# First version of a hand-synchronised two-layer graph kernel: Chebyshev convolution with residual layernorm, then graph attention with residual layernorm, pipelined over batch pairs

A Trainium2 kernel in raw Bass, reviewed for correctness before it was run.

## The reference

~~~python
import numpy as np
import jax
import jax.numpy as jnp
def _softmax(x, axis=-1):
    return jax.nn.softmax(x, axis=axis)
def _gelu(x):
    return jax.nn.gelu(x, approximate=True)
def _silu(x):
    return jax.nn.silu(x)
def _sigmoid(x):
    return jax.nn.sigmoid(x)
def _layernorm(x, axis=-1, eps=1e-05):
    m = jnp.mean(x, axis=axis, keepdims=True)
    v = jnp.var(x, axis=axis, keepdims=True)
    return (x - m) / jnp.sqrt(v + eps)
def _scatter_add(tgt, idx, src, axis=0):
    return tgt.at[idx].add(src)
def _segment_sum(src, seg, n):
    return jax.ops.segment_sum(src, seg, n)
kernel_name = 'mk_adj_resnorm_d2_adj_r2_614c04'
def setup_inputs(seed: int=0):
    np.random.seed(seed)
    _w = jnp.asarray
    def _rec_inputs():
        import jax
        import jax.numpy as jnp
        _gk = jax.random.key(seed)
        x = 7.22e-05 + 1 * jax.random.normal(jax.random.fold_in(_gk, 1), (8, 1024, 128), jnp.float32)
        _a = jax.random.bernoulli(jax.random.fold_in(_gk, 2), 0.00195312, (1024, 1024))
        _a = jnp.logical_or(_a, jnp.swapaxes(_a, -1, -2))
        _a = jnp.logical_or(_a, jnp.eye(1024, dtype=bool))
        _af = _a.astype(jnp.float32)
        _af = _af * jax.random.uniform(jax.random.fold_in(_gk, 3), (1024, 1024), jnp.float32, 0.05, 0.000976562)
        adj = _af
        return (x, adj)
    x, adj = _rec_inputs()
    def _L0_gnn_setup():
        import jax, jax.numpy as jnp
        import numpy as np
        B, N, F_IN, F_OUT, ORDERS = (32, 1024, 128, 128, 2)
        NUM_MATRICES = 2 * ORDERS + 1
        def _cheb_hops(x0, A, orders):
            hops = []
            x1 = jnp.einsum('bnf,nw->bwf', x0, A)
            hops.append(x1)
            xk_1, xk_2 = (x1, x0)
            for _ in range(2, orders + 1):
                x2 = 2.0 * jnp.einsum('bnf,nw->bwf', xk_1, A) - xk_2
                hops.append(x2)
                xk_1, xk_2 = (x2, xk_1)
            return hops
        key = jax.random.key(seed)
        k1, k2, k3, k4, k5 = jax.random.split(key, 5)
        X = jax.random.normal(k1, (B, N, F_IN), dtype=jnp.float32)
        A1 = jax.random.uniform(k2, (N, N), dtype=jnp.float32) * (2.0 / N)
        A2 = jax.random.uniform(k3, (N, N), dtype=jnp.float32) * (2.0 / N)
        stdv = 1.0 / np.sqrt(F_OUT)
        Theta1 = jax.random.uniform(k4, (F_IN * NUM_MATRICES, F_OUT), dtype=jnp.float32, minval=-stdv, maxval=stdv)
        bias = jax.random.uniform(k5, (F_OUT,), dtype=jnp.float32, minval=-stdv, maxval=stdv)
        return {'X': X, 'A1': A1, 'A2': A2, 'Theta1': Theta1, 'bias': bias}
    _L0_gnn_all = _L0_gnn_setup()
    _L0_gnn_in = {k: v for k, v in _L0_gnn_all.items() if k in ('Theta1', 'bias')}
    del _L0_gnn_all
    def _L1_gnn_setup():
        import jax, jax.numpy as jnp
        import numpy as np
        _NEG_INF = -1000000000.0
        ALPHA = 0.2
        key = jax.random.key(seed)
        k0, k1, k2, k3, k4 = jax.random.split(key, 5)
        B, N, F_IN, F_OUT = (8, 1024, 128, 128)
        x = jax.random.normal(k0, (B, N, F_IN), dtype=jnp.float32)
        adj = (jax.random.uniform(k1, (N, N)) < 0.02).astype(jnp.float32)
        W = jax.random.normal(k2, (F_IN, F_OUT), dtype=jnp.float32) * (1.0 / np.sqrt(F_IN))
        bound = float(np.sqrt(6.0 / (F_OUT + 1)))
        a_src = jax.random.uniform(k3, (F_OUT, 1), minval=-bound, maxval=bound, dtype=jnp.float32)
        a_dst = jax.random.uniform(k4, (F_OUT, 1), minval=-bound, maxval=bound, dtype=jnp.float32)
        return {'x': x, 'adj': adj, 'W': W, 'a_src': a_src, 'a_dst': a_dst}
    _L1_gnn_all = _L1_gnn_setup()
    _L1_gnn_in = {k: v for k, v in _L1_gnn_all.items() if k in ('W', 'a_src', 'a_dst')}
    del _L1_gnn_all
    return {'x': x, 'adj': adj, 'L0_gnn_Theta1': _L0_gnn_in['Theta1'], 'L0_gnn_bias': _L0_gnn_in['bias'], 'L1_gnn_W': _L1_gnn_in['W'], 'L1_gnn_a_src': _L1_gnn_in['a_src'], 'L1_gnn_a_dst': _L1_gnn_in['a_dst']}
def reference(x, adj, L0_gnn_Theta1, L0_gnn_bias, L1_gnn_W, L1_gnn_a_src, L1_gnn_a_dst):
    import jax
    import jax.numpy as jnp
    def _L0_gnn_ref(X, A1, A2, Theta1, bias):
        import jax, jax.numpy as jnp
        import numpy as np
        B, N, F_IN, F_OUT, ORDERS = (32, 1024, 128, 128, 2)
        NUM_MATRICES = 2 * ORDERS + 1
        def _cheb_hops(x0, A, orders):
            hops = []
            x1 = jnp.einsum('bnf,nw->bwf', x0, A)
            hops.append(x1)
            xk_1, xk_2 = (x1, x0)
            for _ in range(2, orders + 1):
                x2 = 2.0 * jnp.einsum('bnf,nw->bwf', xk_1, A) - xk_2
                hops.append(x2)
                xk_1, xk_2 = (x2, xk_1)
            return hops
        xs = [X] + _cheb_hops(X, A1, ORDERS) + _cheb_hops(X, A2, ORDERS)
        x = jnp.stack(xs, axis=2)
        b, n = (X.shape[0], X.shape[1])
        x = x.reshape(b, n, -1)
        out = jax.nn.relu(x @ Theta1 + bias)
        return out
    def _L1_gnn_ref(x, adj, W, a_src, a_dst):
        import jax, jax.numpy as jnp
        import numpy as np
        _NEG_INF = -1000000000.0
        ALPHA = 0.2
        h = jnp.einsum('bnf,fo->bno', x, W)
        N = h.shape[1]
        e_src = (h @ a_src)[..., 0]
        e_dst = (h @ a_dst)[..., 0]
        e = jax.nn.leaky_relu(e_src[:, :, None] + e_dst[:, None, :], negative_slope=ALPHA)
        adj_loops = jnp.clip(adj + jnp.eye(N, dtype=adj.dtype), 0.0, None)
        e = jnp.where(adj_loops[None, :, :] == 0, _NEG_INF, e)
        attn = jax.nn.softmax(e, axis=-1)
        attn = jnp.nan_to_num(attn, nan=0.0, posinf=0.0, neginf=0.0)
        h_prime = jnp.einsum('bij,bjo->bio', attn, h)
        return jax.nn.elu(h_prime)
    x = _layernorm(x + _L0_gnn_ref(x, adj, adj, L0_gnn_Theta1, L0_gnn_bias), axis=-1)
    x = _layernorm(x + _L1_gnn_ref(x, adj, L1_gnn_W, L1_gnn_a_src, L1_gnn_a_dst), axis=-1)
    return x
_drawn_inputs = setup_inputs
def setup_inputs(seed=0):
    import zlib
    import numpy as np
    out = dict(_drawn_inputs(seed))
    spreads = {}
    factors = {}
    for name, (base, spread) in spreads.items():
        noise = np.random.default_rng([zlib.crc32(name.encode()), seed]).standard_normal(out[name].shape)
        drawn = base * np.exp(spread * noise) if base else spread * noise
        out[name] = jnp.asarray(drawn.astype(out[name].dtype))
    for name, factor in factors.items():
        out[name] = (out[name] * factor).astype(out[name].dtype)
    return out
~~~

## The kernel

A first version; none has passed the check yet.

The kernel runs both layers on one core, two batch items at a time, with layer 0 of pair t overlapped with layer 1 of pair t-1 through `passes`. Adjacency and hop operands are split into a float32r high part and a residual low part, so each hop takes three float32r products per block instead of full fp32 matmuls. Attention is computed transposed: the ScalarE and VectorE build `max(s+d, 0.2(s+d)) - m` tiles in an eight-slot ring, and TensorE multiplies them with an `haug` matrix whose ones column yields the row sums. All ordering is explicit, through per-purpose semaphores and a `Signal` class that computes the level for each pass and index.

~~~python
from contextlib import ExitStack
import concourse.bass as bass
from concourse import mybir
F32, F32R, BF16, U8 = mybir.dt.float32, mybir.dt.float32r, mybir.dt.bfloat16, mybir.dt.uint8
ALU = mybir.AluOpType
ACT = mybir.ActivationFunctionType
P = 128
B, N, F = 8, 1024, 128
K = N // P
PAIR = 2
GROUPS = B // PAIR
SLOTS = 2 * K
STEPS = PAIR * K
RING = 8
HB, MB = 2, 3
BANK = 512
HW = F + 3
PVW = F + 1
PV_PER_BANK = BANK // PVW
PV_BANKS = -(-K // PV_PER_BANK)
ALPHA, EPS, MASKED = 0.2, 1e-5, -1e30
XT_TILE, D_TILE, JUNK_TILE = 3, 5, 7
MAXES = {0: (0, range(0, 2)), 1: (0, range(2, 4)), 2: (0, range(4, 6)), 3: (0, range(6, 8)),
         4: (1, range(0, 4)), 5: (1, range(4, 8))}
STEPS_IN = {5: [0], 6: [1, 2], 7: [3, 4], 8: [5, 6], 9: [7], 10: [8], 11: [9, 10],
            12: [11, 12], 13: [13], 14: [14], 15: [15]}
EPI_SLOT = 10
class Signal:
    def __init__(self, sem, per, first, unit=1):
        self.sem, self.per, self.first, self.unit = sem, per, first, unit
    def level(self, t, i):
        return (t - self.first) * (self.per * self.unit) + (i + 1) * self.unit
def wait(eng, signal, t, i):
    eng.wait_ge(signal.sem, signal.level(t, i))
def chebyshev_then_attention(nc, x, xt, adj, adjt, theta, bias, w, wt, a_src, a_dst, ident_in, out):
    with ExitStack() as ctx:
        def sb(name, shape, dt=F32):
            return ctx.enter_context(nc.sbuf_tensor(name, shape, dt))
        def sem(name):
            return ctx.enter_context(nc.semaphore(name))
        a_hi = sb("a_hi", [P, K, N], F32R)
        a_lo = sb("a_lo", [P, K, N], F32R)
        neg = sb("neg", [P, K, N], BF16)
        mask_t = sb("mask_t", [P, K, N], U8)
        y_hi = sb("y_hi", [P, K, PAIR * F], F32R)
        y_lo = sb("y_lo", [P, K, PAIR * F], F32R)
        z_hi = sb("z_hi", [P, K, PAIR * F], F32R)
        z_lo = sb("z_lo", [P, K, PAIR * F], F32R)
        xt_sb = sb("xt_sb", [P, K, PAIR, P])
        xn = sb("xn", [P, PAIR, K, F])
        xres = sb("xres", [P, PAIR, K, F])
        haug = sb("haug", [P, PAIR, K, HW])
        rows_ab = sb("rows_ab", [P, PAIR, 2, N])
        ring = sb("ring", [P, RING, N])
        ident = sb("ident", [P, P])
        t24 = sb("t24", [P, F])
        t13 = sb("t13", [P, F])
        t0 = sb("t0", [P, F])
        w_aug = sb("w_aug", [P, F + 2])
        ones = sb("ones", [P, P], F32R)
        bias_r = sb("bias_r", [P, PAIR * F], F32R)
        minus_half = sb("minus_half", [P, 2 * K])
        stats1 = sb("stats1", [P, PAIR, 6])
        mv1 = sb("mv1", [P, K, PAIR, 2])
        rstd1 = sb("rstd1", [P, K, PAIR])
        stats2 = sb("stats2", [P, K, 6])
        mv2 = sb("mv2", [P, K, 2])
        rstd2 = sb("rstd2", [P, K])
        d_col = sb("d_col", [P, PAIR, K])
        d02 = sb("d02", [P, PAIR, K])
        dmax = sb("dmax", [P, K])
        logit = sb("logit", [P, K])
        m_col = sb("m_col", [P, K])
        ab_col = sb("ab_col", [P, PAIR, 2, K])
        rsum = sb("rsum", [P, PAIR, K])
        hop_ps = ctx.enter_context(nc.psum_tensor("hop_ps", [P, HB, BANK], F32))
        misc_ps = ctx.enter_context(nc.psum_tensor("misc_ps", [P, MB, BANK], F32))
        pv_ps = ctx.enter_context(nc.psum_tensor("pv_ps", [P, PV_BANKS, BANK], F32))
        d_row = nc.dram_tensor("d_row", [PAIR, P, K], F32, kind="Internal").ap()
        ab_row = nc.dram_tensor("ab_row", [PAIR, P, 2, K], F32, kind="Internal").ap()
        consts_in, theta_in = sem("consts_in"), sem("theta_in")
        a_in = [sem(f"a_in{k}") for k in range(K)]
        at_in = [sem(f"at_in{k}") for k in range(K)]
        a_hi_done, a_lo_done, neg_done, mask_done = sem("a_hi_done"), sem("a_lo_done"), sem("neg_done"), sem("mask_done")
        theta_done, wa_mm, w_done, half_done, bias_done, dve_setup = (
            sem("theta_done"), sem("wa_mm"), sem("w_done"), sem("half_done"), sem("bias_done"), sem("dve_setup"))
        xt_in = [Signal(sem(f"xt_in{c}"), 1, 0, 16) for c in range(K)]
        x_in = Signal(sem("x_in"), 1, 0, 16)
        y_mm, y_hi_done, y_lo_done = (Signal(sem(s), K, 0) for s in ("y_mm", "y_hi_done", "y_lo_done"))
        hop_mm = Signal(sem("hop_mm"), SLOTS, 0)
        z_hi_done, z_lo_done = (Signal(sem(s), K, 0) for s in ("z_hi_done", "z_lo_done"))
        x1_done, bn1_done, mv1_done, eps1_done, rstd1_done, xn_done = (
            Signal(sem(s), K, 0) for s in ("x1_done", "bn1_done", "mv1_done", "eps1_done", "rstd1_done", "xn_done"))
        tr_mm, xt_ev, h_mm, h_ev = (Signal(sem(s), K, 1) for s in ("tr_mm", "xt_ev", "h_mm", "h_ev"))
        xres_in = Signal(sem("xres_in"), PAIR, 1, 16)
        d_ready, ab_ready = (Signal(sem(s), PAIR, 1) for s in ("d_ready", "ab_ready"))
        d_out, ab_out = (Signal(sem(s), PAIR, 1, 16) for s in ("d_out", "ab_out"))
        d_in = [Signal(sem(f"d_in{b}"), 1, 1, 16) for b in range(PAIR)]
        ab_in = [Signal(sem(f"ab_in{b}"), 1, 1, 16) for b in range(PAIR)]
        max_done, logit_done, m_done = Signal(sem("max_done"), STEPS, 1), Signal(sem("logit_done"), PAIR, 1), Signal(sem("m_done"), PAIR, 1)
        t2_done, z_done, exp_done, p_done, pv_mm = (
            Signal(sem(s), STEPS, 1) for s in ("t2_done", "z_done", "exp_done", "p_done", "pv_mm"))
        rsum_done, elu_done, w_sum, y_done, bn2_done, mv2_done, eps2_done, rstd2_done, out_done = (
            Signal(sem(s), PAIR, 1) for s in
            ("rsum_done", "elu_done", "w_sum", "y_done", "bn2_done", "mv2_done", "eps2_done", "rstd2_done", "out_done"))
        out_stored = Signal(sem("out_stored"), PAIR, 1, 16)
        def passes(eng, one_pass):
            one_pass(0, True, False)
            with eng.Fori(1, GROUPS) as t:
                one_pass(t, True, True)
            one_pass(GROUPS, False, True)
        def misc_free(eng, t, pos, layer0_only):
            prev = pos - MB
            if prev < 0:
                wait(eng, y_lo_done, t - 1, prev + K)
            elif prev < K:
                wait(eng, xt_ev, t, prev)
            elif prev < 2 * K:
                if not layer0_only:
                    wait(eng, h_ev, t, prev - K)
            else:
                wait(eng, y_lo_done, t, prev - 2 * K)
        block = ctx.enter_context(nc.Block())
        @block.sync
        def _(sp):
            for dst, src in ((ident[:], ident_in), (w_aug[:, 0:F], w),
                             (z_hi[:, 0, 0:P].bitcast(F32), wt)) if False else ((ident[:], ident_in), (w_aug[:, 0:F], w)):
                sp.dma_start(dst, src).then_inc(consts_in, 16)
            sp.dma_start(xres[:, 1, 0, :], wt).then_inc(consts_in, 16)
            sp.dma_start(xres[:, 1, 1, 0:1], a_src).then_inc(consts_in, 16)
            sp.dma_start(xres[:, 1, 1, 1:2], a_dst).then_inc(consts_in, 16)
            sp.dma_start(xres[0:1, 1, 2, :], bias).then_inc(consts_in, 16)
            sp.dma_start(xres[1:2, 1, 2, :], bias).then_inc(consts_in, 16)
            for k in range(1, K, 2):
                sp.dma_start(ring[:, k, :], adj[:, k, :]).then_inc(a_in[k], 16)
            sp.dma_start(xn[:], x[0]).then_inc(x_in.sem, 16)
            for k in range(K):
                sp.wait_ge(a_hi_done, k + 1)
                sp.wait_ge(a_lo_done, k + 1)
                sp.wait_ge(neg_done, k + 1)
                sp.dma_start(ring[:, k, :], adjt[:, k, :]).then_inc(at_in[k], 16)
            def one_pass(t, layer0, layer1):
                if not layer1:
                    return
                for b in range(PAIR):
                    wait(sp, d_ready, t, b)
                    sp.dma_start(d_row[b], d_col[:, b, :]).then_inc(d_out.sem, 16)
                    wait(sp, d_out, t, b)
                    sp.dma_start(ring[:, D_TILE + b, :],
                                 d_row[b].rearrange("(o p) k -> o (p k)", o=1).broadcast_to([P, N])).then_inc(d_in[b].sem, 16)
                for b in range(PAIR):
                    wait(sp, ab_ready, t, b)
                    sp.dma_start(ab_row[b], ab_col[:, b]).then_inc(ab_out.sem, 16)
                    wait(sp, ab_out, t, b)
                    sp.dma_start(rows_ab[:, b].rearrange("p a n -> p (a n)"),
                                 ab_row[b].rearrange("(o p) a k -> o (p a k)", o=1).broadcast_to([P, 2 * N])
                                 ).then_inc(ab_in[b].sem, 16)
            passes(sp, one_pass)
        @block.gpsimd
        def _(pool):
            nc.gpsimd.memset(minus_half[:], -0.5).then_inc(half_done, 1)
            pool.wait_ge(half_done, 1)
            def rstd1_of(t, c):
                wait(pool, mv1_done, t, c)
                nc.gpsimd.tensor_scalar(rstd1[:, c, :], mv1[:, c, :, 1], EPS, 1.0, ALU.add, ALU.mult).then_inc(eps1_done.sem, 1)
                wait(pool, eps1_done, t, c)
                nc.gpsimd.tensor_tensor(rstd1[:, c, :], rstd1[:, c, :], minus_half[:, 0:PAIR], ALU.pow).then_inc(rstd1_done.sem, 1)
            def rstd2_of(t, b):
                wait(pool, mv2_done, t, b)
                nc.gpsimd.tensor_scalar(rstd2[:], mv2[:, :, 1], EPS, 1.0, ALU.add, ALU.mult).then_inc(eps2_done.sem, 1)
                wait(pool, eps2_done, t, b)
                nc.gpsimd.tensor_tensor(rstd2[:], rstd2[:], minus_half[:, 0:K], ALU.pow).then_inc(rstd2_done.sem, 1)
            def store(t, b):
                wait(pool, out_done, t, b)
                pool.dma_start(out[t - 1][:, b], xres[:, b]).then_inc(out_stored.sem, 16)
                wait(pool, out_stored, t, b)
            def one_pass(t, layer0, layer1):
                if layer1:
                    wait(pool, xn_done, t - 1, K - 1)
                    for b in range(PAIR):
                        pool.dma_start(xres[:, b], xn[:, b]).then_inc(xres_in.sem, 16)
                    wait(pool, xres_in, t, PAIR - 1)
                    if layer0:
                        wait(pool, tr_mm, t, K - 1)
                        pool.dma_start(xn[:], x[t]).then_inc(x_in.sem, 16)
                for slot in range(SLOTS):
                    if layer0 and slot >= K:
                        rstd1_of(t, slot - K)
                    if layer1 and slot == EPI_SLOT:
                        rstd2_of(t, 0)
                    if layer1 and slot == EPI_SLOT + 1:
                        store(t, 0)
                if layer1:
                    rstd2_of(t, 1)
                    store(t, 1)
            passes(pool, one_pass)
        @block.scalar
        def _(act):
            act.dma_start(xres[:, 0, 0:5, :], theta).then_inc(theta_in, 16)
            for c in range(K):
                act.dma_start(xt_sb[:, c], xt[0][:, c]).then_inc(xt_in[c].sem, 16)
            for k in range(0, K, 2):
                act.dma_start(ring[:, k, :], adj[:, k, :]).then_inc(a_in[k], 16)
            act.wait_ge(wa_mm, 1)
            nc.scalar.copy(w_aug[:, F:F + 2], misc_ps[:, 0, 0:2]).then_inc(w_done, 1)
            def copy_y_hi(t, c):
                wait(act, y_mm, t, c)
                if not (isinstance(t, int) and t == 0):
                    wait(act, hop_mm, t - 1, K - 1)
                nc.scalar.copy(y_hi[:, c, :], misc_ps[:, (2 * K + c) % MB, 0:PAIR * F]).then_inc(y_hi_done.sem, 1)
            def copy_z_hi(t, c):
                wait(act, hop_mm, t, c)
                if not (isinstance(t, int) and t == 0):
                    wait(act, hop_mm, t - 1, SLOTS - 1)
                nc.scalar.copy(z_hi[:, c, :], hop_ps[:, c % HB, 0:PAIR * F]).then_inc(z_hi_done.sem, 1)
            def second_branch(t, s):
                b, k = divmod(s, K)
                if k == 0:
                    wait(act, ab_in[b], t, 0)
                if s == 0:
                    wait(act, max_done, t, STEPS - 1)
                if s >= RING:
                    wait(act, pv_mm, t, s - RING)
                nc.scalar.activation(ring[:, s % RING, :].rearrange("p (k q) -> p k q", k=K),
                                     rows_ab[:, b].rearrange("p (q a k) -> p a k q", a=2, k=K)[:, 1] if False else
                                     rows_ab[:, b].rearrange("p a n -> p (a n)").rearrange("p (q a k) -> p a k q", a=2, k=K)[:, 1],
                                     ACT.Identity, bias=d02[:, b, k:k + 1], scale=1.0).then_inc(t2_done.sem, 1)
            def exp(t, s):
                wait(act, z_done, t, s)
                nc.scalar.activation(ring[:, s % RING, :], ring[:, s % RING, :], ACT.Exp).then_inc(exp_done.sem, 1)
            def elu_parts(t, b):
                wait(act, rsum_done, t, b)
                flat = rows_ab[:, b]
                for i in range(K):
                    src = pv_ps[:, i // PV_PER_BANK, (i % PV_PER_BANK) * PVW + 1:(i % PV_PER_BANK + 1) * PVW]
                    nc.scalar.activation(flat[:, 0, i * F:(i + 1) * F], src, ACT.Relu, scale=rsum[:, b, i:i + 1])
                    last = nc.scalar.activation(flat[:, 1, i * F:(i + 1) * F], src, ACT.Exp, scale=rsum[:, b, i:i + 1])
                last.then_inc(elu_done.sem, 1)
            def one_pass(t, layer0, layer1):
                if layer0 and layer1:
                    for c in range(K):
                        wait(act, hop_mm, t - 1, K + c)
                        act.dma_start(xt_sb[:, c], xt[t][:, c]).then_inc(xt_in[c].sem, 16)
                if layer1:
                    for c in range(K):
                        wait(act, tr_mm, t, c)
                        nc.scalar.copy(ring[:, XT_TILE:XT_TILE + PAIR, c * P:(c + 1) * P],
                                       misc_ps[:, c % MB, 0:PAIR * P].rearrange("p (b q) -> p b q", b=PAIR)
                                       ).then_inc(xt_ev.sem, 1)
                    for i in range(K):
                        b, half = divmod(i, K // 2)
                        wait(act, h_mm, t, i)
                        nc.scalar.copy(haug[:, b, 2 * half:2 * half + 2, 1:HW],
                                       misc_ps[:, (K + i) % MB, :].rearrange("p (e n) -> p e n", e=2)[:, :, 0:F + 2]
                                       ).then_inc(h_ev.sem, 1)
                if layer0:
                    for c in range(K):
                        copy_y_hi(t, c)
                for slot in range(SLOTS):
                    if layer1:
                        for s in STEPS_IN.get(slot, []):
                            if s == 0:
                                second_branch(t, 0)
                            if s + 1 < STEPS and s != K - 1:
                                second_branch(t, s + 1)
                            if s == K:
                                pass
                            exp(t, s)
                            if s == K - 1:
                                second_branch(t, K)
                        if slot == EPI_SLOT:
                            elu_parts(t, 0)
                    if layer0 and slot < K:
                        copy_z_hi(t, slot)
                if layer1:
                    elu_parts(t, 1)
            passes(act, one_pass)
        @block.tensor
        def _(pe):
            pe.wait_ge(consts_in, 16 * 7)
            nc.tensor.matmul(misc_ps[:, 0, 0:2], xres[:, 1, 0, :], xres[:, 1, 1, 0:2], start=True, stop=True).then_inc(wa_mm, 1)
            pe.wait_ge(theta_done, 3)
            pe.wait_ge(w_done, 1)
            def transpose_x(t, c):
                wait(pe, xn_done, t - 1, c)
                misc_free(pe, t, c, False)
                for b in range(PAIR):
                    mm = nc.tensor.transpose(misc_ps[:, c % MB, b * P:(b + 1) * P], xn[:, b, c, :], ident[:])
                mm.then_inc(tr_mm.sem, 1)
            def project_h(t, i):
                b, half = divmod(i, K // 2)
                wait(pe, xt_ev, t, 2 * half + 1)
                misc_free(pe, t, K + i, False)
                for e in range(2):
                    k = 2 * half + e
                    mm = nc.tensor.matmul(misc_ps[:, (K + i) % MB, e * 256:e * 256 + F + 2],
                                          ring[:, XT_TILE + b, k * P:(k + 1) * P], w_aug[:], start=True, stop=True)
                mm.then_inc(h_mm.sem, 1)
            def project_y(t, c, layer1):
                pos = 2 * K + c
                wait(pe, xt_in[c], t, 0)
                if layer1 or c >= MB:
                    misc_free(pe, t, pos, not layer1)
                for b in range(PAIR):
                    mm = nc.tensor.matmul(misc_ps[:, pos % MB, b * F:(b + 1) * F], xt_sb[:, c, b, :], t24[:],
                                          start=True, stop=True)
                mm.then_inc(y_mm.sem, 1)
            def hop(t, slot):
                second, c = divmod(slot, K)
                hi, lo = (z_hi, z_lo) if second else (y_hi, y_lo)
                th = t0 if second else t13
                if c == 0:
                    wait(pe, z_lo_done if second else y_lo_done, t, K - 1)
                prev = slot - HB
                if prev >= K:
                    wait(pe, x1_done, t, prev - K)
                elif prev >= 0:
                    wait(pe, z_lo_done, t, prev)
                elif not (isinstance(t, int) and t == 0):
                    wait(pe, x1_done, t - 1, prev + K)
                dst = hop_ps[:, slot % HB, 0:PAIR * F]
                for k in range(K):
                    if isinstance(t, int) and slot == 0:
                        pe.wait_ge(a_lo_done, k + 1)
                        pe.wait_ge(a_hi_done, k + 1)
                    for n, (sta, mov) in enumerate(((a_hi, hi), (a_hi, lo), (a_lo, hi))):
                        nc.tensor.matmul(dst, sta[:, k, c * P:(c + 1) * P], mov[:, k, :],
                                         start=(k == 0 and n == 0), stop=False)
                if second:
                    nc.tensor.matmul(dst, ones[:], bias_r[:], start=False, stop=False)
                for b in range(PAIR):
                    mm = nc.tensor.matmul(dst[:, b * F:(b + 1) * F], xt_sb[:, c, b, :], th[:],
                                          start=False, stop=(b == PAIR - 1), skip_group_check=True)
                mm.then_inc(hop_mm.sem, 1)
            def pv(t, s):
                b, k = divmod(s, K)
                wait(pe, p_done, t, s)
                if s == K:
                    wait(pe, elu_done, t, 0)
                for i in range(K):
                    bank, at = divmod(i, PV_PER_BANK)
                    mm = nc.tensor.matmul(pv_ps[:, bank, at * PVW:(at + 1) * PVW],
                                          ring[:, s % RING, i * P:(i + 1) * P], haug[:, b, k, 0:PVW],
                                          start=(k == 0 and at == 0), stop=(k == K - 1), skip_group_check=True)
                mm.then_inc(pv_mm.sem, 1)
            def one_pass(t, layer0, layer1):
                if layer1:
                    for c in range(K):
                        transpose_x(t, c)
                    for i in range(K):
                        project_h(t, i)
                if layer0:
                    for c in range(K):
                        project_y(t, c, layer1)
                for slot in range(SLOTS):
                    if layer0:
                        hop(t, slot)
                    if layer1:
                        for s in STEPS_IN.get(slot - 1, []):
                            pv(t, s)
                if layer1:
                    for s in STEPS_IN[SLOTS - 1]:
                        pv(t, s)
            passes(pe, one_pass)
        @block.vector
        def _(dve):
            v = nc.vector
            chain = [0]
            def link(ins):
                chain[0] += 1
                ins.then_inc(dve_setup, 1)
                dve.wait_ge(dve_setup, chain[0])
            dve.wait_ge(theta_in, 16)
            th = xres[:, 0]
            link(v.tensor_tensor(t24[:], th[:, 2, :], th[:, 4, :], ALU.add))
            v.tensor_tensor(t0[:], th[:, 0, :], t24[:], ALU.subtract).then_inc(theta_done, 1)
            v.tensor_tensor(t13[:], th[:, 1, :], th[:, 3, :], ALU.add).then_inc(theta_done, 1)
            dve.wait_ge(theta_done, 2)
            v.tensor_scalar(t24[:], t24[:], 2.0, None, ALU.mult).then_inc(theta_done, 1)
            dve.wait_ge(consts_in, 16 * 7)
            link(v.memset(haug[:, :, :, 0:1], 1.0))
            link(v.memset(xres[:, 1, 3, :], 1.0))
            link(v.tensor_copy(ones[:], xres[:, 1, 3, :]))
            link(v.memset(xres[:, 1, 4, :], 0.0))
            link(v.tensor_copy(bias_r[:, 0:F], xres[:, 1, 4, :]))
            link(v.tensor_copy(bias_r[:, F:2 * F], xres[:, 1, 4, :]))
            two = slice(0, 2)
            link(v.tensor_copy(bias_r[two, 0:F], xres[two, 1, 2, :]))
            link(v.tensor_tensor(xres[two, 1, 3, :], xres[two, 1, 2, :], bias_r[two, 0:F].bitcast(F32), ALU.subtract))
            link(v.tensor_scalar(xres[two, 1, 4, :], bias_r[two, 0:F].bitcast(F32), ident[two, 0:1], None, ALU.mult))
            for b in range(PAIR):
                link(v.scalar_tensor_tensor(bias_r[two, b * F:(b + 1) * F], xres[two, 1, 3, :], ident[two, 1:2],
                                            xres[two, 1, 4, :], ALU.mult, ALU.add))
            def split_a(k):
                dve.wait_ge(a_in[k], 16)
                v.tensor_scalar(neg[:, k, :], ring[:, k, :], 0.0, MASKED, ALU.is_le, ALU.mult).then_inc(dve_setup, 1)
                chain[0] += 1
                dve.wait_ge(a_hi_done, k + 1)
                v.tensor_tensor(a_lo[:, k, :], ring[:, k, :], a_hi[:, k, :].bitcast(F32), ALU.subtract).then_inc(a_lo_done, 1)
                diag = ring[:, k, k * P:(k + 1) * P]
                dve.wait_ge(a_lo_done, k + 1)
                link(v.tensor_tensor(diag, diag, ident[:], ALU.add))
                v.tensor_scalar(neg[:, k, k * P:(k + 1) * P], diag, 0.0, MASKED, ALU.is_le, ALU.mult).then_inc(neg_done, 1)
            def mask_of(k):
                dve.wait_ge(at_in[k], 16)
                link(v.tensor_scalar(mask_t[:, k, :], ring[:, k, :], 0.0, None, ALU.is_gt))
                diag = ring[:, k, k * P:(k + 1) * P]
                link(v.tensor_tensor(diag, diag, ident[:], ALU.add))
                v.tensor_scalar(mask_t[:, k, k * P:(k + 1) * P], diag, 0.0, None, ALU.is_gt).then_inc(mask_done, 1)
            def sub_y_lo(t, c):
                wait(dve, y_hi_done, t, c)
                v.tensor_tensor(y_lo[:, c, :], misc_ps[:, (2 * K + c) % MB, 0:PAIR * F], y_hi[:, c, :].bitcast(F32),
                                ALU.subtract).then_inc(y_lo_done.sem, 1)
            def sub_z_lo(t, c):
                wait(dve, z_hi_done, t, c)
                v.tensor_tensor(z_lo[:, c, :], hop_ps[:, c % HB, 0:PAIR * F], z_hi[:, c, :].bitcast(F32),
                                ALU.subtract).then_inc(z_lo_done.sem, 1)
            def residual0(t, c):
                if c == 0:
                    wait(dve, x_in, t, 0)
                wait(dve, hop_mm, t, K + c)
                v.scalar_tensor_tensor(xn[:, :, c, :], hop_ps[:, c % HB, 0:PAIR * F].rearrange("p (b f) -> p b f", b=PAIR),
                                       0.0, xn[:, :, c, :], ALU.max, ALU.add).then_inc(x1_done.sem, 1)
                wait(dve, x1_done, t, c)
                for b in range(PAIR):
                    last = v.bn_stats(stats1[:, b, :], xn[:, b, c, :])
                last.then_inc(bn1_done.sem, 1)
                wait(dve, bn1_done, t, c)
                for b in range(PAIR):
                    last = v.bn_aggr(mv1[:, c, b, :], stats1[:, b, :])
                last.then_inc(mv1_done.sem, 1)
            def normalise0(t, c):
                wait(dve, rstd1_done, t, c)
                for b in range(PAIR):
                    last = v.tensor_scalar(xn[:, b, c, :], xn[:, b, c, :], mv1[:, c, b, 0:1], rstd1[:, c, b:b + 1],
                                           ALU.subtract, ALU.mult)
                last.then_inc(xn_done.sem, 1)
            def d_columns(t, b):
                wait(dve, h_ev, t, (b + 1) * K // 2 - 1)
                v.tensor_copy(d_col[:, b, :], haug[:, b, :, F + 2])
                v.tensor_scalar(d02[:, b, :], haug[:, b, :, F + 2], ALPHA, None, ALU.mult).then_inc(d_ready.sem, 1)
            def masked_max(t, b, k):
                if k == 0:
                    wait(dve, d_in[b], t, 0)
                v.tensor_tensor_reduce(ring[:, JUNK_TILE, :].rearrange("p (k q) -> p k q", k=K),
                                       neg[:, k, :].rearrange("p (k q) -> p k q", k=K),
                                       ring[:, D_TILE + b, :].rearrange("p (q k) -> p k q", k=K),
                                       1.0, 4 * MASKED, ALU.add, ALU.max, dmax[:, k:k + 1]).then_inc(max_done.sem, 1)
                wait(dve, max_done, t, b * K + k)
            def ab_columns(t, b):
                s = haug[:, b, :, F + 1]
                v.tensor_tensor(logit[:], s, dmax[:], ALU.add).then_inc(logit_done.sem, 1)
                wait(dve, logit_done, t, b)
                v.scalar_tensor_tensor(m_col[:], logit[:], ALPHA, logit[:], ALU.mult, ALU.max).then_inc(m_done.sem, 1)
                wait(dve, m_done, t, b)
                v.tensor_tensor(ab_col[:, b, 0, :], s, m_col[:], ALU.subtract)
                v.scalar_tensor_tensor(ab_col[:, b, 1, :], s, ALPHA, m_col[:], ALU.mult, ALU.subtract).then_inc(ab_ready.sem, 1)
            def exponent(t, s):
                b, k = divmod(s, K)
                if k == 0:
                    wait(dve, ab_in[b], t, 0)
                wait(dve, t2_done, t, s)
                tile = ring[:, s % RING, :].rearrange("p (k q) -> p k q", k=K)
                v.scalar_tensor_tensor(tile, rows_ab[:, b].rearrange("p a n -> p (a n)").rearrange("p (q a k) -> p a k q", a=2, k=K)[:, 0],
                                       haug[:, b, k, F + 2:F + 3], tile, ALU.add, ALU.max).then_inc(z_done.sem, 1)
            def mask_p(t, s):
                wait(dve, exp_done, t, s)
                v.scalar_tensor_tensor(ring[:, s % RING, :], ring[:, s % RING, :], 1.0, mask_t[:, s % K, :],
                                       ALU.min, ALU.mult).then_inc(p_done.sem, 1)
            def row_sums(t, b):
                wait(dve, pv_mm, t, (b + 1) * K - 1)
                for bank in range(PV_BANKS):
                    lo, hi = bank * PV_PER_BANK, min(K, (bank + 1) * PV_PER_BANK)
                    last = v.reciprocal(rsum[:, b, lo:hi], pv_ps[:, bank, 0:(hi - lo - 1) * PVW + 1:PVW])
                last.then_inc(rsum_done.sem, 1)
            def residual1(t, b):
                wait(dve, elu_done, t, b)
                wait(dve, xres_in, t, PAIR - 1)
                y = xres[:, b].rearrange("p k f -> p (k f)")
                v.scalar_tensor_tensor(y, rows_ab[:, b, 1, :], 1.0, y, ALU.min, ALU.add).then_inc(w_sum.sem, 1)
                wait(dve, w_sum, t, b)
                v.scalar_tensor_tensor(y, rows_ab[:, b, 0, :], -1.0, y, ALU.add, ALU.add).then_inc(y_done.sem, 1)
                wait(dve, y_done, t, b)
                for k in range(K):
                    last = v.bn_stats(stats2[:, k, :], xres[:, b, k, :])
                last.then_inc(bn2_done.sem, 1)
                wait(dve, bn2_done, t, b)
                for k in range(K):
                    last = v.bn_aggr(mv2[:, k, :], stats2[:, k, :])
                last.then_inc(mv2_done.sem, 1)
            def normalise1(t, b):
                wait(dve, rstd2_done, t, b)
                for k in range(K):
                    last = v.tensor_scalar(xres[:, b, k, :], xres[:, b, k, :], mv2[:, k, 0:1], rstd2[:, k:k + 1],
                                           ALU.subtract, ALU.mult)
                last.then_inc(out_done.sem, 1)
            for k in range(K):
                split_a(k)
            def one_pass(t, layer0, layer1):
                if layer1:
                    for b in range(PAIR):
                        d_columns(t, b)
                if layer0:
                    for c in range(K):
                        sub_y_lo(t, c)
                if layer0 and not layer1:
                    for k in range(K):
                        mask_of(k)
                for slot in range(SLOTS):
                    if layer1:
                        if slot in MAXES:
                            b, blocks = MAXES[slot]
                            for k in blocks:
                                masked_max(t, b, k)
                            if blocks[-1] == K - 1:
                                ab_columns(t, b)
                        for s in STEPS_IN.get(slot, []):
                            exponent(t, s)
                            if s % K:
                                mask_p(t, s - 1)
                            if s % K == K - 1:
                                mask_p(t, s)
                        if slot == EPI_SLOT:
                            row_sums(t, 0)
                            residual1(t, 0)
                        if slot == EPI_SLOT + 1:
                            normalise1(t, 0)
                    if layer0:
                        if slot < K:
                            sub_z_lo(t, slot)
                        else:
                            residual0(t, slot - K)
                            if slot > K:
                                normalise0(t, slot - K - 1)
                if layer0:
                    normalise0(t, K - 1)
                if layer1:
                    row_sums(t, 1)
                    residual1(t, 1)
                    normalise1(t, 1)
            passes(dve, one_pass)
def kernel(**inputs):
    import numpy as np
    import concourse.bacc as bacc
    from concourse.bass_utils import run_bass_kernel_spmd
    x, adj = np.asarray(inputs["x"]), np.asarray(inputs["adj"])
    theta, w = np.asarray(inputs["L0_gnn_Theta1"]), np.asarray(inputs["L1_gnn_W"])
    blocks = theta.shape[0] // F
    by_block = lambda a: a.reshape(P, K, P, K).transpose(0, 1, 3, 2).reshape(P, K, N)
    laid = {
        "x": x.reshape(GROUPS, PAIR, P, K, F).transpose(0, 2, 1, 3, 4),
        "xt": x.reshape(GROUPS, PAIR, P, K, F).transpose(0, 4, 3, 1, 2),
        "adj": by_block(adj),
        "adjt": by_block(adj.T),
        "theta": theta.reshape(blocks, F, F).transpose(1, 0, 2),
        "bias": np.asarray(inputs["L0_gnn_bias"]).reshape(1, F),
        "w": w,
        "wt": w.T,
        "a_src": np.asarray(inputs["L1_gnn_a_src"]),
        "a_dst": np.asarray(inputs["L1_gnn_a_dst"]),
        "ident_in": np.eye(P, dtype=np.float32),
    }
    laid = {name: np.ascontiguousarray(a) for name, a in laid.items()}
    nc = bacc.Bacc("TRN2", target_bir_lowering=False, num_devices=1)
    aps = {name: nc.dram_tensor(f"in_{name}", a.shape, mybir.dt.from_np(a.dtype), kind="ExternalInput").ap()
           for name, a in laid.items()}
    out = nc.dram_tensor("out_0", [GROUPS, P, PAIR, K, F], F32, kind="ExternalOutput").ap()
    chebyshev_then_attention(nc, out=out, **aps)
    r = run_bass_kernel_spmd(nc, [{f"in_{name}": a for name, a in laid.items()}], core_ids=[0])
    got = np.asarray(r.results[0]["out_0"])
    return got.reshape(GROUPS, P, PAIR, K, F).transpose(0, 2, 1, 3, 4).reshape(B, N, F)
~~~

## The check

The check is the build for the chip, then a run in the instruction-level simulator with its race detector on. The run must end, and the outputs must be finite and agree with the reference within bounds. The ways it can end:

A. it passes
B. a data race: two accesses to the same memory (SBUF, PSUM or DRAM) that nothing orders, a PSUM bank conflict among them
C. a semaphore race: a wait that different increments can meet, or an increment or clear that is not ordered with a wait and can change what the wait sees
D. deadlock or hang: instructions wait on each other for ever, whether the build finds the cycle, the simulator stops, or the run times out
E. NaN or inf turns up in an output or on the way
F. wrong values: finite, but they differ from the reference by more than the check allows
G. a read of memory that was never written or still holds another tile's data, or an access out of bounds
H. the build refuses the kernel: no space, an operand or instruction that the hardware rules do not allow, or a check of the builder such as low-precision accumulation
I. the chip stops the program with an error

## The review, before the run

**Setup semaphores, counts against waits.**
- `consts_in`: the conditional tuple takes its second arm, so `ident` and `w_aug` give 2 DMAs. `wt`, `a_src`, `a_dst` and two `bias` loads bring it to 7, which matches `16 * 7`.
- `theta_done`: 3 increments from VectorE in order. PE waits for 3, and the doubling of `t24` waits for 2.
- `wa_mm` and `w_done`: one increment each. PE reuses misc bank 0 only after `w_done`.
- `a_in[k]`: even k come from the ScalarE queue, odd k from sync, 16 each.
- `a_lo_done` and `neg_done`: one increment per `split_a(k)`.
- `a_hi_done`: PE waits on it in `hop`, VectorE in `split_a` and sync before loading `adjt`. **No instruction increments it.**

**The high part of the adjacency (least trusted).** `a_hi` is allocated as float32r. It is read as the stationary operand in `hop` and in `v.tensor_tensor(a_lo[:, k, :], ring[:, k, :], a_hi[:, k, :].bitcast(F32), ALU.subtract)`. Nothing writes it.

The ScalarE block would be the natural home, since it makes `y_hi` and `z_hi`. It issues its loads, waits for `wa_mm`, copies two columns of `w_aug`, and goes directly to the pass functions. `copy_y_hi` and `copy_z_hi` are its only high-part copies. GpSimd does only `minus_half`, the two rstd chains and DMAs. The VectorE block splits off only `neg` and `a_lo`.

With `a_hi_done` fixed at 0, each engine stops as follows:
- VectorE finishes the theta and bias setup and the first `neg` write, then blocks in `split_a(0)` at `dve.wait_ge(a_hi_done, k + 1)`, which needs 1.
- Sync blocks at `sp.wait_ge(a_hi_done, k + 1)` for k = 0.
- PE issues `project_y` for c = 0, 1, 2 into banks 1, 2, 0. At c = 3, `pos` is 19 and `prev` is 16, so it waits for `y_lo_done` level 1, which VectorE would supply after `split_a`.
- ScalarE copies `y_hi` for c = 0..2, then waits for the fourth `y_mm`.
- GpSimd waits for the first `mv1_done`.

All five are stuck in pass 0. The wait also prevents the unwritten bytes of `a_hi` from being read, so NaN or an uninitialised read does not come first.

**Races before the stop.** Setup DMAs write disjoint bytes. VectorE's dependent setup steps go through `link` or `theta_done`. PE's early writes to misc banks 1, 2 and 0 are each read only after `y_mm`, in a bank PE is not rewriting. No conflict is visible.

**Space.** The SBUF tensors total about 210,100 bytes per partition, under the roughly 208 KiB (212,992 bytes) that the Trainium skill's page "SBUF — State Buffer" gives as usable. PSUM is 2 + 3 + 3 = 8 banks, exactly all of them. About 80 semaphores are used, of the 256 on the core, of which some are reserved.

**Build risk.** The symbolic `t` in `wait_ge`, `tensor_tensor_reduce`, GpSimd `pow`, and mixed float32r and fp32 matmuls in one accumulation group could each be refused. Nothing shown proves any of them illegal. A verifier that demands a rounding producer for float32r operands could also object to `a_hi`.

**Later passes, if reached.**
- `STEPS_IN` covers steps 0 to 15 once. `second_branch(s)` for s ≥ 8 waits for `pv_mm` of s - 8, which PE reaches in time.
- `elu_parts(0)` and `row_sums(0)` at slot 10 need `pv(7)`, which PE issues after `hop(10)`. No cycle appears.
- `pv` step 8 waits for `elu_done`, so the PV banks are not overwritten early.
- `xt_sb` is refilled only after `hop_mm` of K + c, its last reader.
- Host layouts for `x`, `xt`, `adj` and `theta` match the tile shapes.

**Numerics.** Dropping the low-times-low product is small. The row maximum is exact through `neg`, and `min(…, 1)` caps masked exponentials before the zero mask.

Chances: A 1%, B 2%, C 1%, D 86%, E 1%, F 1%, G 2%, H 5%, I 1%.

Forecast: D.

## The result

The version deadlocked.

~~~text
DeadlockException: Deadlock detected!
simulate(): machine quiescent with 49 timeline(s) still parked — deadlock:
  core 0 I-154: parked on SemWait { wait: SyncWait { sync_type: semaphore, id: 145, ant_name: Some("mv1_done"), wait_mode: sem_ge_imm, wait_value: Some(1), wait_reg: None }, receive_overhead_ns: 35 }
  core 0 I-156: parked on DeviceAcquire { device: Engine { engine: Pool, component: WAIT_STAGE }, role: OTHER, parts: DeviceParts { mask: 65535, mode: 0 } }
  core 0 I-158: parked on DeviceAcquire { device: Engine { engine: Pool, component: WAIT_STAGE }, role: OTHER, parts: DeviceParts { mask: 65535, mode: 0 } }
  core 0 I-160: parked on DeviceAcquire { device: Engine { engine: Pool, component: WAIT_STAGE }, role: OTHER, parts: DeviceParts { mask: 65535, mode: 0 } }
  core 0 I-162: parked on DeviceAcquire { device: Engine { engine: Pool, component: WAIT_STAGE }, role: OTHER, parts: DeviceParts { mask: 65535, mode: 0 } }
  core 0 I-164: parked on DeviceAcquire { device: Engine { engine: Pool, component: WAIT_STAGE }, role: OTHER, parts: DeviceParts { mask: 65535, mode: 0 } }
  core 0 I-166: parked on DeviceAcquire { device: Engine { engine: Pool, component: WAIT_STAGE }, role: OTHER, parts: DeviceParts { mask: 65535, mode: 0 } }
  core 0 I-168: parked on DeviceAcquire { device: Engine { engine: Pool, component: WAIT_STAGE }, role: OTHER, parts: DeviceParts { mask: 65535, mode: 0 } }
  core 0 I-170: parked on DeviceAcquire { device: Engine { engine: Pool, component: WAIT_STAGE }, role: OTHER, parts: DeviceParts { mask: 65535, mode: 0 } }
  core 0 I-178: parked on DeviceAcquire { device: Engine { engine: Pool, component: ISSUE_QUEUE }, role: OTHER, parts: DeviceParts { mask: 65535, mode: 0 } }
  core 0 I-2313: parked on SemWait { wait: SyncWait { sync_type: semaphore, id: 118, ant_name: Some("a_hi_done"), wait_mode: sem_ge_imm, wait_value: Some(1), wait_reg: None }, receive_overhead_ns: 7 }
  core 0 I-2315: parked on DeviceAcquire { device: Engine { engine: DVE, component: WAIT_STAGE }, role: OTHER, parts: DeviceParts { mask: 65535, mode: 0 } }
  core 0 I-2317: parked on DeviceAcquire { device: Engine { engine: DVE, component: WAIT_STAGE }, role: OTHER, parts: DeviceParts { mask: 65535, mode: 0 } }
  core 0 I-2319: parked on DeviceAcquire { device: Engine { engine: DVE, component: WAIT_STAGE }, role: OTHER, parts: DeviceParts { mask: 65535, mode: 0 } }
  core 0 I-2321: parked on DeviceAcquire { device: Engine { engine: DVE, component: WAIT_STAGE }, role: OTHER, parts: DeviceParts 
~~~

## The repair

A later version passed the same check. Against the failing version:

~~~diff
--- before.py
+++ after.py
@@ -30,8 +30,17 @@
         self.sem, self.per, self.first, self.unit = sem, per, first, unit
     def level(self, t, i):
         return (t - self.first) * (self.per * self.unit) + (i + 1) * self.unit
-def wait(eng, signal, t, i):
-    eng.wait_ge(signal.sem, signal.level(t, i))
+def wait(eng, signal, t, i, up=None):
+    level = signal.level(t, i)
+    if up is not None:
+        if not isinstance(level, int):
+            register = eng.alloc_register()
+            eng.reg_mov(register, level)
+            level = register
+        eng.wait_ge(up, 1)
+    eng.wait_ge(signal.sem, level)
+    if up is not None and not isinstance(level, int):
+        eng.free_register(level)
 def chebyshev_then_attention(nc, x, xt, adj, adjt, theta, bias, w, wt, a_src, a_dst, ident_in, out):
     with ExitStack() as ctx:
         def sb(name, shape, dt=F32):
@@ -123,8 +132,7 @@
         block = ctx.enter_context(nc.Block())
         @block.sync
         def _(sp):
-            for dst, src in ((ident[:], ident_in), (w_aug[:, 0:F], w),
-                             (z_hi[:, 0, 0:P].bitcast(F32), wt)) if False else ((ident[:], ident_in), (w_aug[:, 0:F], w)):
+            for dst, src in ((ident[:], ident_in), (w_aug[:, 0:F], w)):
                 sp.dma_start(dst, src).then_inc(consts_in, 16)
             sp.dma_start(xres[:, 1, 0, :], wt).then_inc(consts_in, 16)
             sp.dma_start(xres[:, 1, 1, 0:1], a_src).then_inc(consts_in, 16)
@@ -142,6 +150,13 @@
             def one_pass(t, layer0, layer1):
                 if not layer1:
                     return
+                wait(sp, xn_done, t - 1, K - 1)
+                for b in range(PAIR):
+                    sp.dma_start(xres[:, b], xn[:, b]).then_inc(xres_in.sem, 16)
+                if layer0:
+                    wait(sp, xres_in, t, PAIR - 1, theta_done)
+                    wait(sp, tr_mm, t, K - 1)
+                    sp.dma_start(xn[:], x[t]).then_inc(x_in.sem, 16)
                 for b in range(PAIR):
                     wait(sp, d_ready, t, b)
                     sp.dma_start(d_row[b], d_col[:, b, :]).then_inc(d_out.sem, 16)
@@ -155,34 +170,26 @@
                     sp.dma_start(rows_ab[:, b].rearrange("p a n -> p (a n)"),
                                  ab_row[b].rearrange("(o p) a k -> o (p a k)", o=1).broadcast_to([P, 2 * N])
                                  ).then_inc(ab_in[b].sem, 16)
+                wait(sp, out_stored, t, PAIR - 1, theta_done)
             passes(sp, one_pass)
         @block.gpsimd
         def _(pool):
             nc.gpsimd.memset(minus_half[:], -0.5).then_inc(half_done, 1)
             pool.wait_ge(half_done, 1)
             def rstd1_of(t, c):
-                wait(pool, mv1_done, t, c)
+                wait(pool, mv1_done, t, c, half_done)
                 nc.gpsimd.tensor_scalar(rstd1[:, c, :], mv1[:, c, :, 1], EPS, 1.0, ALU.add, ALU.mult).then_inc(eps1_done.sem, 1)
                 wait(pool, eps1_done, t, c)
                 nc.gpsimd.tensor_tensor(rstd1[:, c, :], rstd1[:, c, :], minus_half[:, 0:PAIR], ALU.pow).then_inc(rstd1_done.sem, 1)
             def rstd2_of(t, b):
-                wait(pool, mv2_done, t, b)
+                wait(pool, mv2_done, t, b, half_done)
                 nc.gpsimd.tensor_scalar(rstd2[:], mv2[:, :, 1], EPS, 1.0, ALU.add, ALU.mult).then_inc(eps2_done.sem, 1)
                 wait(pool, eps2_done, t, b)
                 nc.gpsimd.tensor_tensor(rstd2[:], rstd2[:], minus_half[:, 0:K], ALU.pow).then_inc(rstd2_done.sem, 1)
             def store(t, b):
-                wait(pool, out_done, t, b)
+                wait(pool, out_done, t, b, half_done)
                 pool.dma_start(out[t - 1][:, b], xres[:, b]).then_inc(out_stored.sem, 16)
-                wait(pool, out_stored, t, b)
             def one_pass(t, layer0, layer1):
-                if layer1:
-                    wait(pool, xn_done, t - 1, K - 1)
-                    for b in range(PAIR):
-                        pool.dma_start(xres[:, b], xn[:, b]).then_inc(xres_in.sem, 16)
-                    wait(pool, xres_in, t, PAIR - 1)
-                    if layer0:
-                        wait(pool, tr_mm, t, K - 1)
-                        pool.dma_start(xn[:], x[t]).then_inc(x_in.sem, 16)
                 for slot in range(SLOTS):
                     if layer0 and slot >= K:
                         rstd1_of(t, slot - K)
@@ -203,6 +210,9 @@
                 act.dma_start(ring[:, k, :], adj[:, k, :]).then_inc(a_in[k], 16)
             act.wait_ge(wa_mm, 1)
             nc.scalar.copy(w_aug[:, F:F + 2], misc_ps[:, 0, 0:2]).then_inc(w_done, 1)
+            for k in range(K):
+                act.wait_ge(a_in[k], 16)
+                nc.scalar.copy(a_hi[:, k, :], ring[:, k, :]).then_inc(a_hi_done, 1)
             def copy_y_hi(t, c):
                 wait(act, y_mm, t, c)
                 if not (isinstance(t, int) and t == 0):
@@ -222,7 +232,6 @@
                 if s >= RING:
                     wait(act, pv_mm, t, s - RING)
                 nc.scalar.activation(ring[:, s % RING, :].rearrange("p (k q) -> p k q", k=K),
-                                     rows_ab[:, b].rearrange("p (q a k) -> p a k q", a=2, k=K)[:, 1] if False else
                                      rows_ab[:, b].rearrange("p a n -> p (a n)").rearrange("p (q a k) -> p a k q", a=2, k=K)[:, 1],
                                      ACT.Identity, bias=d02[:, b, k:k + 1], scale=1.0).then_inc(t2_done.sem, 1)
             def exp(t, s):
@@ -324,13 +333,15 @@
                         pe.wait_ge(a_lo_done, k + 1)
                         pe.wait_ge(a_hi_done, k + 1)
                     for n, (sta, mov) in enumerate(((a_hi, hi), (a_hi, lo), (a_lo, hi))):
-                        nc.tensor.matmul(dst, sta[:, k, c * P:(c + 1) * P], mov[:, k, :],
-                                         start=(k == 0 and n == 0), stop=False)
-                if second:
-                    nc.tensor.matmul(dst, ones[:], bias_r[:], start=False, stop=False)
-                for b in range(PAIR):
-                    mm = nc.tensor.matmul(dst[:, b * F:(b + 1) * F], xt_sb[:, c, b, :], th[:],
-                                          start=False, stop=(b == PAIR - 1), skip_group_check=True)
+                        last = k == K - 1 and n == 2
+                        if last:
+                            for b in range(PAIR):
+                                nc.tensor.matmul(dst[:, b * F:(b + 1) * F], xt_sb[:, c, b, :], th[:],
+                                                 start=False, stop=False)
+                            if second:
+                                nc.tensor.matmul(dst, ones[:], bias_r[:], start=False, stop=False)
+                        mm = nc.tensor.matmul(dst, sta[:, k, c * P:(c + 1) * P], mov[:, k, :],
+                                              start=(k == 0 and n == 0), stop=last)
                 mm.then_inc(hop_mm.sem, 1)
             def pv(t, s):
                 b, k = divmod(s, K)
@@ -425,7 +436,7 @@
                 for b in range(PAIR):
                     last = v.bn_stats(stats1[:, b, :], xn[:, b, c, :])
                 last.then_inc(bn1_done.sem, 1)
-                wait(dve, bn1_done, t, c)
+                wait(dve, bn1_done, t, c, theta_done)
                 for b in range(PAIR):
                     last = v.bn_aggr(mv1[:, c, b, :], stats1[:, b, :])
                 last.then_inc(mv1_done.sem, 1)
@@ -441,12 +452,12 @@
                 v.tensor_scalar(d02[:, b, :], haug[:, b, :, F + 2], ALPHA, None, ALU.mult).then_inc(d_ready.sem, 1)
             def masked_max(t, b, k):
                 if k == 0:
-                    wait(dve, d_in[b], t, 0)
+                    wait(dve, d_in[b], t, 0, theta_done)
                 v.tensor_tensor_reduce(ring[:, JUNK_TILE, :].rearrange("p (k q) -> p k q", k=K),
                                        neg[:, k, :].rearrange("p (k q) -> p k q", k=K),
                                        ring[:, D_TILE + b, :].rearrange("p (q k) -> p k q", k=K),
                                        1.0, 4 * MASKED, ALU.add, ALU.max, dmax[:, k:k + 1]).then_inc(max_done.sem, 1)
-                wait(dve, max_done, t, b * K + k)
+                wait(dve, max_done, t, b * K + k, theta_done)
             def ab_columns(t, b):
                 s = haug[:, b, :, F + 1]
                 v.tensor_tensor(logit[:], s, dmax[:], ALU.add).then_inc(logit_done.sem, 1)
@@ -484,7 +495,7 @@
                 for k in range(K):
                     last = v.bn_stats(stats2[:, k, :], xres[:, b, k, :])
                 last.then_inc(bn2_done.sem, 1)
-                wait(dve, bn2_done, t, b)
+                wait(dve, bn2_done, t, b, theta_done)
                 for k in range(K):
                     last = v.bn_aggr(mv2[:, k, :], stats2[:, k, :])
                 last.then_inc(mv2_done.sem, 1)
~~~

## Which parts matter

Each of these was run through the same check:

- only the part of the repair at lines 33 to 127 (from `def wait(eng, signal, t, i):`) of the failing version: deadlocked, as before
- the repair without its part at lines 145 to 158 (from `for b in range(PAIR):`) of the failing version: deadlocked, as before
- the repair without its part at lines 164 to 185 (from `wait(pool, mv1_done, t, c)`) of the failing version: failed with a data race ("RaceCondition: Single-core race (core 0) / WRITE(xres) without proper synchronization with prior op WRITE(xres) that updates xres_in to 16, but this WRITE only waited on xres_in >= 0. Both are SDMA packets (numbered per (queue, engine) ring, over the whole run, in the order their producers registered them): prior is packets on HWDGE queue of SP (qSPDynamicHW) engines 0,1,2,3,4,5,6,7,8,9,10,11,12,13,14,15 (#20 on engine 0); current is packets on SWDGE queue 0 (qPoolDynamic) engines 0,1,2,3,4,5,6,7,8,9,10,11,12,13,14,15 (#0 on engine 0): different DMA queu")
- the repair without its part at lines 206 to 225 (from `def copy_y_hi(t, c):`) of the failing version: deadlocked, as before
- the repair without its part at lines 444 to 487 (from `wait(dve, d_in[b], t, 0)`) of the failing version: passed the check

## Why

**The fault.** The code of three engines holds waits on `a_hi_done`, and no line of the failing version increments it. No line writes `a_hi` either.

The waits, in code order:
- sync, in its setup loop: `sp.wait_ge(a_hi_done, k + 1)`, just before it loads `adjt`.
- TensorE, in `hop`: `pe.wait_ge(a_hi_done, k + 1)`.
- VectorE, in `split_a`, which runs before its `passes`: `dve.wait_ge(a_hi_done, k + 1)`.

This is a missing producer, not a cycle of holders. ScalarE goes from `nc.scalar.copy(w_aug[:, F:F + 2], misc_ps[:, 0, 0:2]).then_inc(w_done, 1)` directly to its pass functions. Those fill `y_hi` and `z_hi` but never `a_hi`.

**How the message comes about.**
- VectorE reaches `split_a(0)` and needs `a_hi_done` at 0 + 1 = 1. The tool prints `a_hi_done` with `wait_value: Some(1)`, and the next parked entries belong to DVE.
- GpSimd's first pass wait is `wait(pool, mv1_done, t, c)` with t = 0 and c = 0. Its level is (0 − 0)·8 + 1 = 1, as printed. `mv1_done` is incremented in `residual0`, which VectorE calls only after its `split_a` loop.
- By the code, TensorE stops at `project_y` for c = 3, where `prev` = 19 − 3 = 16 asks for `y_lo_done` level 1. `sub_y_lo` too is called only after the `split_a` loop. ScalarE then waits for the fourth `y_mm`. The printed message is cut off before it shows these.
- The entries at `WAIT_STAGE` and `ISSUE_QUEUE` acquire a pipeline stage, not a semaphore. They are consistent with instructions queued behind those waits.

**What removes it.** The added ScalarE loop does: `act.wait_ge(a_in[k], 16)`, then `nc.scalar.copy(a_hi[:, k, :], ring[:, k, :]).then_inc(a_hi_done, 1)`. The repair without lines 206 to 225 deadlocks. The only other change in that part deletes an arm under `if False`, which never executes.

This is a cure. The loop writes the missing data, and the increment sits on the copy that writes it. The copy's read of `ring` is also ordered: VectorE's later diagonal write and sync's `adjt` load both come after `a_hi_done`. An increment added without such a copy would have released readers of unwritten bytes (not run).

**What does not bear on this message.**
- The new `wait` helper and the deleted `if False` tuple, alone, deadlock as before.
- The `theta_done` arguments in lines 444 to 487 can be dropped, and the check still passes.
- The `xn` to `xres` copies and the `xn` reload move from GpSimd to sync. The two halves of that move depend on each other.
  - With only the removal kept, nobody issues them. By the code, VectorE would stop in `residual0` at t = 1, needing `x_in` at 32 when only 16 has arrived. That run's trace is not printed.
  - With only the addition kept, both engines write `xres`, which is the race shown between the SP and Pool queues.
  - Neither run says the move was needed.

**Not settled.** The copy loop by itself was not run. Whether the move, the reordering of products in `hop`, or the extra argument on `bn1_done` cures a second fault that the deadlock hid is open. The `hop` and `bn1_done` parts were not run separately.

## On a chip

A chip would hang too: sync and VectorE would wait on a semaphore that no instruction raises, the other three engines would wait for work that comes after VectorE's stop, and the run would end in a timeout. This rests on the code and on the Trainium skill's page "Debugging Trainium Hangs", which lists unsatisfiable semaphore waits among the causes of a kernel-level hang.

## The review in hindsight

The review was right, and the deciding step was its count of increments against waits: "**No instruction increments it.**" It then searched the ScalarE, GpSimd and VectorE blocks for a writer of `a_hi` and found none. That also settled D over E and G, because the wait stops VectorE before the unwritten bytes can be read.

Its trace of the stop agrees with the tool on both semaphores printed: VectorE at `a_hi_done` level 1 and GpSimd at `mv1_done` level 1. Its stopping points for TensorE and ScalarE follow from the code but lie beyond the printed part of the message.

One sentence is loose: "All five are stuck in pass 0." Sync and VectorE are stuck in their setup loops, before `passes` is called.

Its clean findings on later passes were not tested by any run of this version. The repair also changes code there, so they stand neither confirmed nor refuted.

## What to carry to other kernels

In a kernel ordered by hand, list every semaphore with all its increments and all its waits, and do the same for the writers and readers of every buffer. A semaphore that is waited on above its starting value and never incremented hangs the engine that reaches the wait. An on-chip buffer that is read and never written is a fault as well, even where a wait keeps the read from happening. Put the increment on the instruction that writes the data. When a DMA is moved from one engine to another, remove the old issue and add the new one together: half of such a move gave a deadlock one way and a data race the other.
